# A change to a kernel

A Trainium2 kernel in Tile for eight cores. Each change is traced through the code before it is run; then its result is given, and at the end why.

## The inputs

From the reference program:

~~~python
kernel_name = 'mk_prb_d1_jaxref_r8_3da866'
~~~

The reference program's inputs, by name, type and shape, before any split over the cores:

~~~text
L0_attn_x: bfloat16 [16, 256, 128]
L0_attn_in_proj_w: bfloat16 [4, 384, 128]
L0_attn_in_proj_b: bfloat16 [4, 384]
L0_attn_out_proj_w: bfloat16 [4, 128, 128]
L0_attn_out_proj_b: bfloat16 [4, 128]
L0_attn_ffn1_w: bfloat16 [4, 512, 128]
L0_attn_ffn1_b: bfloat16 [4, 512]
L0_attn_ffn2_w: bfloat16 [4, 128, 512]
L0_attn_ffn2_b: bfloat16 [4, 128]
L0_attn_ln1_w: bfloat16 [4, 128]
L0_attn_ln1_b: bfloat16 [4, 128]
L0_attn_ln2_w: bfloat16 [4, 128]
L0_attn_ln2_b: bfloat16 [4, 128]
L0_attn_final_w: bfloat16 [128]
L0_attn_final_b: bfloat16 [128]
L0_ffn_router_prob: bfloat16 [4, 256, 4]
L0_ffn_norm_w: bfloat16 [128]
L0_ffn_norm_b: bfloat16 [128]
L0_ffn_q_w: bfloat16 [128, 128]
L0_ffn_q_b: bfloat16 [128]
L0_ffn_k_w: bfloat16 [128, 128]
L0_ffn_k_b: bfloat16 [128]
L0_ffn_v_w: bfloat16 [128, 128]
L0_ffn_v_b: bfloat16 [128]
L0_ffn_o_w: bfloat16 [128, 128]
L0_ffn_o_b: bfloat16 [128]
~~~

## The kernel

This version passes the check below. Lines that stand in the diff are not repeated here, as marked.

~~~python
import numpy as np
import ml_dtypes
from concourse import mybir
from concourse.mybir import ActivationFunctionType as AF
from concourse.mybir import AluOpType as ALU
BF = mybir.dt.bfloat16
F32 = mybir.dt.float32
AX = mybir.AxisListType.X
L, D, H, T, NB = 4, 128, 16, 256, 2
EPS = 1e-5
BIG = 1.0e30
def input_shard_spec():
    return {"L0_attn_x": (("core_a", "core_b", "hbm"), None, None)}
def _bf(a):
    return np.asarray(a, np.float32).astype(ml_dtypes.bfloat16)
def _constants():
    c = {}
    p = np.arange(128)
    c["ident"] = np.eye(128)
    km = np.zeros((128, 4, 256))
    for j in range(4):
        km[(p // 8) % 4 == j, j, :] = 1.0
    c["kmask"] = km
    sl = np.zeros((128, 128))
# ... lines 25 to 35 stand in the diff
            hi = _bf(v).astype(np.float64)
            mid = _bf(v - hi).astype(np.float64)
            lo = _bf(v - hi - mid).astype(np.float64)
            for r, part in enumerate((hi, mid, lo)):
                sr[32 * g + r, j] = part
                lc[32 * g + 4 + r, j] = part
            lc[32 * g + j, j] = 1.0
        for j in range(2):
            lcf[32 * g + j, j] = 1.0
    ml = np.zeros((128, 4, 128))
    mlt = np.zeros((128, 4, 128))
    idr = np.zeros((128, 4, 32))
    n = np.arange(128)
    for l in range(32):
        idr[p % 32 == l, :, l] = 1.0
# ... lines 51 to 57 stand in the diff
        a2 = a.reshape(128, -1)
        out[n] = (off, a.shape[1:])
        off += a2.shape[1]
        parts.append(_bf(a2))
    return np.ascontiguousarray(np.concatenate(parts, 1)), out
def kernel(tc, ins, outs):
    nc = tc.nc
    I = {k[3:]: v[tuple(slice(None) for _ in v.shape)] for k, v in ins.items()}
    out = outs[0][:, :, :]
# ... lines 67 to 98 stand in the diff
            if len(shp) == 2:
                v = v.rearrange("p (a b) -> p a b", a=shp[0])
            return v
# ... lines 102 to 399 stand in the diff
                    for kb in range(2):
                        P.matmul(pov[:, qb, h, :], pf[kb][:, h, 128 * qb:128 * qb + 128], vaf[2 * b + kb][:, h, :], start=(kb == 0), stop=(kb == 1))
            rc = sm.tile([128, 2, 8, 1], F32, tag="rcf", name="rcf")
# ... lines 403 to 444 stand in the diff
~~~

## The check

Each version is built for the chip and then run in the instruction-level simulator with its race detector on. The run must end, and the outputs must be finite and agree with the reference within bounds. A version can fail by a data race, a semaphore race, a deadlock, NaN or inf, wrong values, a read of memory that it has not written, or a refusal by the build. The simulator fills memory that was never written with NaN and refuses most reads of bytes that still belong to an earlier tile. Tile gives a tile its slot at its first write; tiles of one tag take their slots in the order in which the code first writes them, while other ready work may be reordered; a deadlock over slots is found when the kernel is built.

## Change 1, to the kernel above

~~~diff
--- before.py
+++ after.py
@@ -25,11 +25,9 @@
     sr = np.zeros((128, 4, 256))
     lc = np.zeros((128, 4, 256))
     lcf = np.zeros((128, 2, 128))
-    m4 = np.zeros((128, 128))
     k = np.arange(256)
     for g in range(4):
         sl[32 * g:32 * g + 3] = 1.0
-        m4[:, 32 * g + 4:32 * g + 7] = 1.0
         for j in range(4):
             slope = np.float64(2.0 ** (-0.5 * (4 * g + j + 1)))
             v = (np.float32(slope) * k).astype(np.float64)
@@ -51,7 +49,7 @@
         for cc in range(4):
             ml[p % 32 == l, cc, :] = np.where(n < 32 * cc + l, -BIG, 0.0)
             mlt[p % 32 == l, cc, :] = np.where(n > 32 * cc + l, -BIG, 0.0)
-    c.update(sl=sl, sr=sr, lc=lc, lcf=lcf, m4=m4, ml=ml, mlt=mlt, idr=idr)
+    c.update(sl=sl, sr=sr, lc=lc, lcf=lcf, ml=ml, mlt=mlt, idr=idr)
     out, off = {}, 0
     parts = []
     for n, a in c.items():
@@ -67,32 +65,85 @@
     V, S, G, P, SY = nc.vector, nc.scalar, nc.gpsimd, nc.tensor, nc.sync
     carr, cofs = _constants()
     ctab = nc.inline_tensor(carr, name="ctab")
-    c32 = np.zeros((128, 130), np.float32)
-    c32[:, :128] = np.eye(128)
+    csel = np.zeros((128, 2), np.float32)
     for j in range(2):
-        c32[(np.arange(128) // 16) % 2 == j, 128 + j] = 1.0
-    ctab32 = nc.inline_tensor(c32, name="ctab32")
+        csel[(np.arange(128) // 16) % 2 == j, j] = 1.0
+    ctab32 = nc.inline_tensor(csel, name="ctab32")
     from contextlib import ExitStack
+    import heapq
     with ExitStack() as es:
         con = es.enter_context(tc.sbuf_pool(name="con", bufs=1))
         wk = es.enter_context(tc.sbuf_pool(name="wk", bufs=2))
-        sm = es.enter_context(tc.sbuf_pool(name="sm", bufs=4))
-        pb = es.enter_context(tc.sbuf_pool(name="pb", bufs=2))
+        sm = es.enter_context(tc.sbuf_pool(name="sm", bufs=3))
+        pb = es.enter_context(tc.sbuf_pool(name="pb", bufs=1))
         ps = es.enter_context(tc.psum_pool(name="ps", bufs=3))
         pt_ = es.enter_context(tc.psum_pool(name="pt", bufs=3))
-        pm = es.enter_context(tc.psum_pool(name="pm", bufs=2))
+        pm = es.enter_context(tc.psum_pool(name="pm", bufs=1))
         def stile():
             return ps.tile([128, 512], F32, tag="s", name="s")
-        def ttile():
-            return pt_.tile([128, 512], F32, tag="t", name="t")
-        def mis(dt=F32):
-            return pm.tile([128, 512 if dt == F32 else 1024], dt, tag="mis", name="mis")
+        def ttile(dt=F32):
+            return pt_.tile([128, 512 if dt == F32 else 1024], dt, tag="t", name="t")
+        def mis(b, dt=F32):
+            return pm.tile([128, 512 if dt == F32 else 1024], dt, tag=f"mis{b}", name="mis")
         xin = con.tile([128, 4, 128], BF, name="xin")
+        ct = con.tile([128, carr.shape[1]], BF, name="ct")
+        vrow = con.tile([128, 128], BF, name="vrow")
+        wnat = [con.tile([128, 12, 128], BF, name=f"wnat{l}") for l in range(L)]
+        wfn = con.tile([128, 4, 128], BF, name="wfn")
+        ct32 = con.tile([128, 2], F32, name="ct32")
+        bc = con.tile([128, 12, 128], BF, name="bc")
+        nA = cofs["sl"][0]
+        V.memset(vrow[:], 0.0)
+        rows, n = {}, 0
+        vec = []
+        for nm, ap in (
+            ("ln1w", I["attn_ln1_w"]), ("ln1b", I["attn_ln1_b"]),
+            ("bi", I["attn_in_proj_b"].rearrange("l (c d) -> (l c) d", d=128)),
+            ("nw", I["ffn_norm_w"].rearrange("(o d) -> o d", o=1)),
+            ("nb", I["ffn_norm_b"].rearrange("(o d) -> o d", o=1)),
+            ("qb", I["ffn_q_b"].rearrange("(o d) -> o d", o=1)),
+            ("ln2w", I["attn_ln2_w"]), ("ln2b", I["attn_ln2_b"]),
+            ("b1", I["attn_ffn1_b"].rearrange("l (c d) -> (l c) d", d=128)),
+        ):
+            rows[nm] = n
+            vec.append((n, ap))
+            n += ap.shape[0]
+        def vload(eng, i):
+            r, ap = vec[i]
+            eng.dma_start(out=vrow[r:r + ap.shape[0], :], in_=ap)
+        def wload(eng, l, part):
+            w = wnat[l]
+            if part == 0:
+                eng.dma_start(out=w[:, 0:3, :], in_=I["attn_in_proj_w"][l].rearrange("(c o) d -> o c d", o=128))
+            elif part == 1:
+                eng.dma_start(out=w[:, 3, :], in_=I["attn_out_proj_w"][l])
+            elif part == 2:
+                eng.dma_start(out=w[:, 4:8, :], in_=I["attn_ffn1_w"][l].rearrange("(c o) d -> o c d", o=128))
+            else:
+                eng.dma_start(out=w[:, 8:12, :], in_=I["attn_ffn2_w"][l].rearrange("o (c d) -> o c d", d=128))
         SY.dma_start(out=xin[:], in_=I["attn_x"].rearrange("b (q p) d -> p (b q) d", p=128))
-        ct = con.tile([128, carr.shape[1]], BF, name="ct")
-        S.dma_start(out=ct[:], in_=ctab[:])
-        ct32 = con.tile([128, 130], F32, name="ct32")
-        S.dma_start(out=ct32[:], in_=ctab32[:])
+        S.dma_start(out=ct[:, 0:nA], in_=ctab[:, 0:nA])
+        wload(SY, 0, 0)
+        vload(S, 0)
+        vload(S, 1)
+        vload(S, 2)
+        for i in range(3, 9):
+            vload(G, i)
+        SY.dma_start(out=wfn[:, 0, :], in_=I["ffn_q_w"])
+        SY.dma_start(out=wfn[:, 1, :], in_=I["ffn_k_w"])
+        S.dma_start(out=ct[:, nA:], in_=ctab[:, nA:])
+        G.dma_start(out=ct32[:], in_=ctab32[:])
+        SY.dma_start(out=wfn[:, 2, :], in_=I["ffn_v_w"])
+        SY.dma_start(out=wfn[:, 3, :], in_=I["ffn_o_w"])
+        for part in (1, 2, 3):
+            wload(SY, 0, part)
+        for i, nm in ((8, "ffn_v_b"), (9, "ffn_o_b"), (10, "attn_final_w"), (11, "attn_final_b")):
+            G.dma_start(out=bc[:, i, :], in_=I[nm].rearrange("(o d) -> o d", o=1).broadcast_to([128, 128]))
+        G.dma_start(out=bc[:, 0:4, :], in_=I["attn_out_proj_b"].unsqueeze(0).broadcast_to([128, 4, 128]))
+        G.dma_start(out=bc[:, 4:8, :], in_=I["attn_ffn2_b"].unsqueeze(0).broadcast_to([128, 4, 128]))
+        for l in range(1, L):
+            for part in range(4):
+                wload(SY, l, part)
         def C(n):
             o, shp = cofs[n]
             v = ct[:, o:o + int(np.prod(shp))]
@@ -102,298 +153,284 @@
         ident = C("ident")
         nhalf = con.tile([128, 4], F32, name="nhalf")
         V.memset(nhalf[:], -0.5)
-        rows = {}
-        vrow = con.tile([128, 128], BF, name="vrow")
-        V.memset(vrow[:], 0.0)
-        n = 0
-        for nm, ap in (
-            ("bi", I["attn_in_proj_b"].rearrange("l (c d) -> (l c) d", d=128)),
-            ("b1", I["attn_ffn1_b"].rearrange("l (c d) -> (l c) d", d=128)),
-            ("ln1w", I["attn_ln1_w"]), ("ln1b", I["attn_ln1_b"]),
-            ("ln2w", I["attn_ln2_w"]), ("ln2b", I["attn_ln2_b"]),
-            ("nw", I["ffn_norm_w"].rearrange("(o d) -> o d", o=1)),
-            ("nb", I["ffn_norm_b"].rearrange("(o d) -> o d", o=1)),
-            ("qb", I["ffn_q_b"].rearrange("(o d) -> o d", o=1)),
-            ("kb", I["ffn_k_b"].rearrange("(o d) -> o d", o=1)),
-        ):
-            r = ap.shape[0]
-            SY.dma_start(out=vrow[n:n + r, :], in_=ap)
-            rows[nm] = n
-            n += r
-        vps = mis(BF)
-        P.transpose(vps[:, :128], vrow[:], ident)
+        m4 = [con.tile([128, 128], BF, name=f"m4_{i}") for i in range(4)]
+        m4f = [con.tile([128, 128], BF, name=f"m4f_{i}") for i in range(4)]
+        va = [con.tile([128, 16, 9], BF, name=f"va{i}") for i in range(4)]
+        vaf = [con.tile([128, 8, 17], BF, name=f"vaf{i}") for i in range(4)]
+        xfT = con.tile([128, 2, 256], BF, name="xfT")
+        oTf = [con.tile([128, 256], BF, name=f"oTf{b}") for b in range(NB)]
+        for i in range(4):
+            V.memset(m4[i][:], 0.0)
+            V.memset(m4[i][:].rearrange("p (g c) -> p g c", g=4)[:, :, 4:7], 1.0)
+            V.memset(va[i][:], 1.0)
+        for i in range(4):
+            V.memset(m4f[i][:], 0.0)
+            V.memset(vaf[i][:], 1.0)
+        V.memset(xfT[:], 0.0)
+        for b in range(NB):
+            V.memset(oTf[b][:], 0.0)
         vcol = con.tile([128, 128], F32, name="vcol")
-        V.tensor_copy(vcol[:], vps[:, :128])
         def col(nm, i=0):
             return vcol[:, rows[nm] + i:rows[nm] + i + 1]
         qs8 = float(8 ** -0.5)
         bqs = con.tile([128, 4], F32, name="bqs")
-        for l in range(L):
-            V.tensor_scalar(bqs[:, l:l + 1], col("bi", 3 * l), qs8, None, ALU.mult)
-        bc = con.tile([128, 16, 128], BF, name="bc")
-        G.dma_start(out=bc[:, 0:4, :], in_=I["attn_in_proj_b"][:, 256:384].unsqueeze(0).broadcast_to([128, 4, 128]))
-        G.dma_start(out=bc[:, 4:8, :], in_=I["attn_out_proj_b"].unsqueeze(0).broadcast_to([128, 4, 128]))
-        G.dma_start(out=bc[:, 8:12, :], in_=I["attn_ffn2_b"].unsqueeze(0).broadcast_to([128, 4, 128]))
-        for i, nm in enumerate(("ffn_v_b", "ffn_o_b", "attn_final_w", "attn_final_b")):
-            G.dma_start(out=bc[:, 12 + i, :], in_=I[nm].rearrange("(o d) -> o d", o=1).broadcast_to([128, 128]))
-        wnat = []
-        for l in range(L):
-            w = con.tile([128, 12, 128], BF, name=f"wnat{l}")
-            SY.dma_start(out=w[:, 0:3, :], in_=I["attn_in_proj_w"][l].rearrange("(c o) d -> o c d", o=128))
-            SY.dma_start(out=w[:, 3, :], in_=I["attn_out_proj_w"][l])
-            SY.dma_start(out=w[:, 4:8, :], in_=I["attn_ffn1_w"][l].rearrange("(c o) d -> o c d", o=128))
-            SY.dma_start(out=w[:, 8:12, :], in_=I["attn_ffn2_w"][l].rearrange("o (c d) -> o c d", d=128))
-            wnat.append(w)
-        wfn = con.tile([128, 4, 128], BF, name="wfn")
-        for i, nm in enumerate(("q", "k", "v", "o")):
-            SY.dma_start(out=wfn[:, i, :], in_=I[f"ffn_{nm}_w"])
-        wT = []
-        def prep_weights(l):
+        bcx = con.tile([128, 4, 128], F32, name="bcx")
+        wT = {}
+        def vec_setup():
+            vps = ttile(BF)
+            P.transpose(vps[:, :128], vrow[:], ident)
+            V.tensor_copy(vcol[:], vps[:, :128])
+            for l in range(L):
+                V.tensor_scalar(bqs[:, l:l + 1], col("bi", 3 * l), qs8, None, ALU.mult)
+        def prep_qkv(l):
             t = con.tile([128, 12, 128], BF, name=f"wT{l}")
+            wT[l] = t
             tv = t[:].rearrange("p a b -> p (a b)")
-            for c0 in (0, 6):
-                pt = mis(BF)
-                for c in range(6):
-                    P.transpose(pt[:, c * 128:(c + 1) * 128], wnat[l][:, c0 + c, :], ident)
-                S.copy(tv[:, c0 * 128:(c0 + 6) * 128], pt[:, 0:768])
-            wT.append(t)
-        m4 = [con.tile([128, 128], BF, name=f"m4_{i}") for i in range(4)]
-        m4f = [con.tile([128, 128], BF, name=f"m4f_{i}") for i in range(4)]
-        va = [con.tile([128, 16, 9], BF, name=f"va{i}") for i in range(4)]
-        vaf = [con.tile([128, 8, 17], BF, name=f"vaf{i}") for i in range(4)]
-        for i in range(4):
-            G.tensor_copy(m4[i][:], C("m4"))
-            G.memset(m4f[i][:], 0.0)
-            G.memset(va[i][:], 1.0)
-            G.memset(vaf[i][:], 1.0)
-        def stats(src, nb):
-            st = sm.tile([128, nb, 6], F32, tag=f"st{nb}", name="st")
-            mv = sm.tile([128, nb, 2], F32, tag=f"mv{nb}", name="mv")
-            rs = sm.tile([128, nb], F32, tag=f"rs{nb}", name="rs")
-            for i in range(nb):
+            pt = ttile(BF)
+            for c in range(3):
+                P.transpose(pt[:, c * 128:(c + 1) * 128], wnat[l][:, c, :], ident)
+            S.copy(tv[:, 0:384], pt[:, 0:384])
+        def prep_rest(l):
+            t = wT[l]
+            tv = t[:].rearrange("p a b -> p (a b)")
+            pt = ttile(BF)
+            for c in range(3, 8):
+                P.transpose(pt[:, (c - 3) * 128:(c - 2) * 128], wnat[l][:, c, :], ident)
+            V.tensor_copy(tv[:, 384:1024], pt[:, 0:640])
+            pt = ttile(BF)
+            for c in range(8, 12):
+                P.transpose(pt[:, (c - 8) * 128:(c - 7) * 128], wnat[l][:, c, :], ident)
+            S.copy(tv[:, 1024:1536], pt[:, 0:512])
+            bvb = wk.tile([128, 128], BF, tag="bvb", name="bvb")
+            G.tensor_copy(bvb[:], col("bi", 3 * l + 2).broadcast_to([128, 128]))
+            pt = ttile()
+            P.matmul(pt[:, 0:128], bvb[:], t[:, 3, :], start=True, stop=True)
+            V.tensor_tensor(bcx[:, l, :], pt[:, 0:128], bc[:, l, :], ALU.add)
+        def stats(src, b):
+            st = sm.tile([128, 2, 6], F32, tag=f"st{b}", name="st")
+            mv = sm.tile([128, 2, 2], F32, tag=f"mv{b}", name="mv")
+            rs = sm.tile([128, 2], F32, tag=f"rs{b}", name="rs")
+            for i in range(2):
                 V.bn_stats(st[:, i, :], src[:, i, :])
-            for i in range(nb):
+            for i in range(2):
                 V.bn_aggr(mv[:, i, :], st[:, i, :])
-            V.tensor_scalar(rs[:], mv[:, :, 1], EPS, None, ALU.add)
-            G.tensor_tensor(rs[:], rs[:], nhalf[:, 0:nb], ALU.pow)
+            G.tensor_scalar(rs[:], mv[:, :, 1], EPS, None, ALU.add)
+            G.tensor_tensor(rs[:], rs[:], nhalf[:, 0:2], ALU.pow)
             return mv, rs
+        def norm_T(src, b, wcol, bcol, tag):
+            mv, rs = stats(src, b)
+            nmr = sm.tile([128, 2], F32, tag=f"nmr{b}", name="nmr")
+            G.scalar_tensor_tensor(nmr[:], mv[:, :, 0], -1.0, rs[:], ALU.mult, ALU.mult)
+            xh = wk.tile([128, 2, 128], BF, tag=f"xh{b}", name="xh")
+            G.tensor_scalar(xh[:, 0, :], src[:, 0, :], rs[:, 0:1], nmr[:, 0:1], ALU.mult, ALU.add)
+            S.activation(xh[:, 1, :], src[:, 1, :], AF.Identity, bias=nmr[:, 1:2], scale=rs[:, 1:2])
+            pt = mis(b, BF)
+            for i in (1, 0):
+                P.transpose(pt[:, i * 128:(i + 1) * 128], xh[:, i, :], ident)
+            xT = wk.tile([128, 256], BF, tag=f"xT{b}", name="xT")
+            V.tensor_scalar(xT[:], pt[:, 0:256], wcol, bcol, ALU.mult, ALU.add)
+            return xT
         x = [con.tile([128, 2, 128], F32, name=f"x{b}") for b in range(NB)]
         base = [con.tile([128, 2, 128], F32, name=f"base{b}") for b in range(NB)]
-        xnf = [con.tile([128, 2, 128], F32, name=f"xnf{b}") for b in range(NB)]
-        for b in range(NB):
+        def input_norm(b):
             xi = xin[:, 2 * b:2 * b + 2, :]
-            mv, rs = stats(xi, 2)
+            mv, rs = stats(xi, b)
             for i in range(2):
                 V.tensor_scalar(x[b][:, i, :], xi[:, i, :], mv[:, i, 0:1], rs[:, i:i + 1], ALU.subtract, ALU.mult)
-        def layer(l):
+        def RG(g):
+            return slice(32 * g, 32 * g + 32)
+        def skew(tiles, dt):
+            n_ = len(tiles)
+            for i in range(n_ + 2):
+                for st in range(3):
+                    if 0 <= i - st < n_:
+                        tiles[i - st][st]()
+                yield dt
+        def layer(b, l):
             W = wT[l]
-            for b in range(NB):
-                mv, rs = stats(x[b], 2)
-                xh = wk.tile([128, 2, 128], BF, tag="xh", name="xh")
-                for i in range(2):
-                    G.tensor_scalar(xh[:, i, :], x[b][:, i, :], mv[:, i, 0:1], rs[:, i:i + 1], ALU.subtract, ALU.mult)
-                xb = wk.tile([128, 2, 128], F32, tag="xb", name="xb")
-                G.tensor_tensor(xb[:], x[b][:], bc[:, 4 + l, :].unsqueeze(1).broadcast_to([128, 2, 128]), ALU.add)
-                pt = mis(BF)
-                for i in range(2):
-                    P.transpose(pt[:, i * 128:(i + 1) * 128], xh[:, i, :], ident)
-                xT = wk.tile([128, 256], BF, tag="xT", name="xT")
-                V.tensor_scalar(xT[:], pt[:, 0:256], col("ln1w", l), col("ln1b", l), ALU.mult, ALU.add)
-                pq = mis()
-                P.matmul(pq[:, 0:256], W[:, 0, :], xT[:], start=True, stop=True)
-                P.matmul(pq[:, 256:512], W[:, 1, :], xT[:], start=True, stop=True)
-                kT = wk.tile([128, 256], BF, tag="kT", name="kT")
-                S.activation(kT[:], pq[:, 256:512], AF.Identity, bias=col("bi", 3 * l + 1))
-                qT = wk.tile([128, 256], BF, tag="qT", name="qT")
-                S.activation(qT[:], pq[:, 0:256], AF.Identity, bias=bqs[:, l:l + 1], scale=qs8)
-                kx = wk.tile([128, 4, 256], BF, tag="kx", name="kx")
-                V.tensor_tensor(kx[:], kT[:].unsqueeze(1).broadcast_to([128, 4, 256]), C("kmask"), ALU.mult)
-                pv = mis()
-                for i in range(2):
-                    P.matmul(pv[:, i * 128:(i + 1) * 128], xT[:, i * 128:(i + 1) * 128], W[:, 2, :], start=True, stop=True)
-                for i in range(2):
-                    V.tensor_tensor(
-                        va[2 * b + i][:, :, 0:8],
-                        pv[:, i * 128:(i + 1) * 128].rearrange("p (h d) -> p h d", h=16),
-                        bc[:, l, :].rearrange("p (h d) -> p h d", h=16), ALU.add)
-                sl, sr, lc, ml, mlt, idr = (C(n_) for n_ in ("sl", "sr", "lc", "ml", "mlt", "idr"))
-                def RG(g):
-                    return slice(32 * g, 32 * g + 32)
-                steps = []
-                def s_tile(qb, g, jj):
-                    r = RG(g)
-                    nj = 4 if qb == 0 else 2
-                    js = slice(nj * jj, nj * jj + nj)
-                    kw = 128 * (qb + 1)
-                    st_ = {}
-                    def main():
-                        st_["t"] = stile()
-                        o = st_["o"] = st_["t"][:].rearrange("p (j k) -> p j k", j=nj)
-                        P.matmul(o, qT[r, 128 * qb:128 * qb + 128], kx[r, js, 0:kw], start=True, stop=False, skip_group_check=True)
-                    def aux():
-                        P.matmul(st_["o"], sl[r, :], sr[r, js, 0:kw], start=False, stop=True, skip_group_check=True)
-                    def mask():
-                        for c in range(4):
-                            P.matmul(st_["o"][:, :, kw - 128 + 32 * c:kw - 96 + 32 * c], ml[r, c, :], idr[r, 0:nj, :], start=False, stop=True, skip_group_check=True)
-                        V.tensor_reduce(m4[2 * b + qb][:, 32 * g + nj * jj:32 * g + nj * jj + nj], st_["o"], AX, ALU.max, negate=True)
-                    return main, aux, mask
-                def t_tile(kb, g, jj):
-                    r = RG(g)
-                    nj = 2 if kb == 0 else 4
-                    q0 = 128 * kb
-                    qw = 256 - q0
-                    st_ = {}
-                    def main():
-                        st_["t"] = ttile()
-                        st_["o"] = st_["t"][:].rearrange("p (j q) -> p j q", j=nj)
-                        for j in range(nj):
-                            P.matmul(st_["o"][:, j, :], kx[r, nj * jj + j, q0:q0 + 128], qT[r, q0:256], start=(j == 0), stop=False, skip_group_check=True)
-                    def aux():
-                        for j in range(nj):
-                            P.matmul(st_["o"][:, j, :], lc[r, nj * jj + j, q0:q0 + 128], R[r, q0:256], start=False, stop=True, skip_group_check=True)
-                    def mask():
-                        for c in range(4):
-                            P.matmul(st_["o"][:, :, 32 * c:32 * c + 32], mlt[r, c, :], idr[r, 0:nj, :], start=False, stop=True, skip_group_check=True)
-                        pk = p0 if kb == 0 else p1
-                        S.activation(pk[:, 4 * g + nj * jj:4 * g + nj * jj + nj, :], st_["o"], AF.Exp)
-                    return main, aux, mask
-                def run(tiles):
-                    n_ = len(tiles)
-                    for i in range(n_ + 2):
-                        for st in range(3):
-                            if 0 <= i - st < n_:
-                                tiles[i - st][st]()
-                run([s_tile(0, g, 0) for g in range(4)] + [s_tile(1, g, jj) for jj in range(2) for g in range(4)])
-                pr = mis(BF)
-                for i in range(2):
-                    P.transpose(pr[:, i * 128:(i + 1) * 128], m4[2 * b + i][:], ident)
-                R = wk.tile([128, 256], BF, tag="R", name="R")
-                V.tensor_copy(R[:], pr[:, 0:256])
-                p0 = pb.tile([128, 16, 256], BF, tag="p0", name="p0")
-                p1 = pb.tile([128, 16, 128], BF, tag="p1", name="p1")
-                run([t_tile(0, g, jj) for jj in range(2) for g in range(4)] + [t_tile(1, g, 0) for g in range(4)])
-                po = mis()
-                pov = po[:, 0:288].rearrange("p (q h d) -> p q h d", q=2, h=16)
-                for h in range(16):
-                    P.matmul(pov[:, 0, h, :], p0[:, h, 0:128], va[2 * b][:, h, :], start=True, stop=True)
-                for h in range(16):
-                    P.matmul(pov[:, 1, h, :], p0[:, h, 128:256], va[2 * b][:, h, :], start=True, stop=False)
-                    P.matmul(pov[:, 1, h, :], p1[:, h, :], va[2 * b + 1][:, h, :], start=False, stop=True)
-                rc = sm.tile([128, 2, 16, 1], F32, tag="rc", name="rc")
-                V.reciprocal(rc[:], pov[:, :, :, 8:9])
-                on = wk.tile([128, 2, 16, 8], BF, tag="on", name="on")
-                V.tensor_tensor(on[:], pov[:, :, :, 0:8], rc[:].broadcast_to([128, 2, 16, 8]), ALU.mult)
-                pt = mis(BF)
-                for i in range(2):
-                    P.transpose(pt[:, i * 128:(i + 1) * 128], on[:, i, :, :].rearrange("p h d -> p (h d)"), ident)
-                oT = wk.tile([128, 256], BF, tag="oT", name="oT")
-                S.copy(oT[:], pt[:, 0:256])
-                pa = mis()
-                for i in range(2):
-                    P.matmul(pa[:, i * 128:(i + 1) * 128], oT[:, i * 128:(i + 1) * 128], W[:, 3, :], start=True, stop=True)
-                V.tensor_tensor(x[b][:], pa[:, 0:256].rearrange("p (a d) -> p a d", a=2), xb[:], ALU.add)
-            for b in range(NB):
-                mv, rs = stats(x[b], 2)
-                xh = wk.tile([128, 2, 128], BF, tag="xh", name="xh2")
-                for i in range(2):
-                    G.tensor_scalar(xh[:, i, :], x[b][:, i, :], mv[:, i, 0:1], rs[:, i:i + 1], ALU.subtract, ALU.mult)
-                xb = wk.tile([128, 2, 128], F32, tag="xb", name="xb2")
-                G.tensor_tensor(xb[:], x[b][:], bc[:, 8 + l, :].unsqueeze(1).broadcast_to([128, 2, 128]), ALU.add)
-                pt = mis(BF)
-                for i in range(2):
-                    P.transpose(pt[:, i * 128:(i + 1) * 128], xh[:, i, :], ident)
-                xT = wk.tile([128, 256], BF, tag="xT", name="xT2")
-                V.tensor_scalar(xT[:], pt[:, 0:256], col("ln2w", l), col("ln2b", l), ALU.mult, ALU.add)
-                hT = wk.tile([128, 4, 256], BF, tag="hT", name="hT")
+            xT = norm_T(x[b], b, col("ln1w", l), col("ln1b", l), "xT")
+            yield 2.2
+            xb = wk.tile([128, 2, 128], F32, tag=f"xb{b}", name="xb")
+            pq = mis(b)
+            P.matmul(pq[:, 256:512], W[:, 1, :], xT[:], start=True, stop=True)
+            P.matmul(pq[:, 0:256], W[:, 0, :], xT[:], start=True, stop=True)
+            kT = wk.tile([128, 256], BF, tag=f"kT{b}", name="kT")
+            S.copy(kT[:], pq[:, 256:512])
+            qT = wk.tile([128, 256], BF, tag=f"qT{b}", name="qT")
+            S.activation(qT[:], pq[:, 0:256], AF.Identity, bias=bqs[:, l:l + 1], scale=qs8)
+            kx = wk.tile([128, 4, 256], BF, tag=f"kx{b}", name="kx")
+            V.tensor_tensor(kx[:], kT[:].unsqueeze(1).broadcast_to([128, 4, 256]), C("kmask"), ALU.mult)
+            yield 1.8
+            sl, sr, lc, ml, mlt, idr = (C(n_) for n_ in ("sl", "sr", "lc", "ml", "mlt", "idr"))
+            def s_tile(qb, g, jj):
+                r = RG(g)
+                nj = 4 if qb == 0 else 2
+                js = slice(nj * jj, nj * jj + nj)
+                kw = 128 * (qb + 1)
+                st_ = {}
+                def main():
+                    st_["t"] = stile()
+                    o = st_["o"] = st_["t"][:].rearrange("p (j k) -> p j k", j=nj)
+                    P.matmul(o, qT[r, 128 * qb:128 * qb + 128], kx[r, js, 0:kw], start=True, stop=False, skip_group_check=True)
+                def aux():
+                    P.matmul(st_["o"], sl[r, :], sr[r, js, 0:kw], start=False, stop=True, skip_group_check=True)
+                def mask():
+                    for c in range(4):
+                        P.matmul(st_["o"][:, :, kw - 128 + 32 * c:kw - 96 + 32 * c], ml[r, c, :], idr[r, 0:nj, :], start=False, stop=True, skip_group_check=True)
+                    V.tensor_reduce(m4[2 * b + qb][:, 32 * g + nj * jj:32 * g + nj * jj + nj], st_["o"], AX, ALU.max, negate=True)
+                return main, aux, mask
+            def t_tile(kb, g, jj):
+                r = RG(g)
+                nj = 2 if kb == 0 else 4
+                q0 = 128 * kb
+                st_ = {}
+                def main():
+                    st_["t"] = ttile()
+                    st_["o"] = st_["t"][:].rearrange("p (j q) -> p j q", j=nj)
+                    for j in range(nj):
+                        P.matmul(st_["o"][:, j, :], kx[r, nj * jj + j, q0:q0 + 128], qT[r, q0:256], start=(j == 0), stop=False, skip_group_check=True)
+                def aux():
+                    for j in range(nj):
+                        P.matmul(st_["o"][:, j, :], lc[r, nj * jj + j, q0:q0 + 128], R[r, q0:256], start=False, stop=True, skip_group_check=True)
+                def mask():
+                    for c in range(4):
+                        P.matmul(st_["o"][:, :, 32 * c:32 * c + 32], mlt[r, c, :], idr[r, 0:nj, :], start=False, stop=True, skip_group_check=True)
+                    pk = p0 if kb == 0 else p1
+                    S.activation(pk[:, 4 * g + nj * jj:4 * g + nj * jj + nj, :], st_["o"], AF.Exp)
+                return main, aux, mask
+            st_ = [s_tile(0, g, 0) for g in range(4)] + [s_tile(1, g, jj) for jj in range(2) for g in range(4)]
+            for k_, dt in enumerate(skew(st_, 0.62)):
+                if k_ == 4:
+                    pv = mis(b)
+                    for i in range(2):
+                        P.matmul(pv[:, i * 128:(i + 1) * 128], xT[:, i * 128:(i + 1) * 128], W[:, 2, :], start=True, stop=True)
+                    for i in range(2):
+                        S.copy(va[2 * b + i][:, :, 0:8], pv[:, i * 128:(i + 1) * 128].rearrange("p (h d) -> p h d", h=16))
+                    G.tensor_tensor(xb[:], x[b][:], bcx[:, l, :].unsqueeze(1).broadcast_to([128, 2, 128]), ALU.add)
+                yield dt
+            pr = mis(b, BF)
+            for i in range(2):
+                P.transpose(pr[:, i * 128:(i + 1) * 128], m4[2 * b + i][:], ident)
+            R = wk.tile([128, 256], BF, tag=f"R{b}", name="R")
+            V.tensor_copy(R[:], pr[:, 0:256])
+            yield 0.8
+            p0 = pb.tile([128, 16, 256], BF, tag=f"p0{b}", name="p0")
+            p1 = pb.tile([128, 16, 128], BF, tag=f"p1{b}", name="p1")
+            yield from skew([t_tile(0, g, jj) for jj in range(2) for g in range(4)] + [t_tile(1, g, 0) for g in range(4)], 0.55)
+            po = mis(b)
+            pov = po[:, 0:288].rearrange("p (q h d) -> p q h d", q=2, h=16)
+            for h in range(16):
+                P.matmul(pov[:, 0, h, :], p0[:, h, 0:128], va[2 * b][:, h, :], start=True, stop=True)
+            for h in range(16):
+                P.matmul(pov[:, 1, h, :], p0[:, h, 128:256], va[2 * b][:, h, :], start=True, stop=False)
+                P.matmul(pov[:, 1, h, :], p1[:, h, :], va[2 * b + 1][:, h, :], start=False, stop=True)
+            rc = sm.tile([128, 2, 16, 1], F32, tag=f"rc{b}", name="rc")
+            V.reciprocal(rc[:], pov[:, :, :, 8:9])
+            on = wk.tile([128, 2, 16, 8], BF, tag=f"on{b}", name="on")
+            V.tensor_tensor(on[:], pov[:, :, :, 0:8], rc[:].broadcast_to([128, 2, 16, 8]), ALU.mult)
+            yield 1.3
+            pt = mis(b, BF)
+            for i in range(2):
+                P.transpose(pt[:, i * 128:(i + 1) * 128], on[:, i, :, :].rearrange("p h d -> p (h d)"), ident)
+            oT = wk.tile([128, 256], BF, tag=f"oT{b}", name="oT")
+            S.copy(oT[:], pt[:, 0:256])
+            pa = mis(b)
+            for i in range(2):
+                P.matmul(pa[:, i * 128:(i + 1) * 128], oT[:, i * 128:(i + 1) * 128], W[:, 3, :], start=True, stop=True)
+            V.tensor_tensor(x[b][:], pa[:, 0:256].rearrange("p (a d) -> p a d", a=2), xb[:], ALU.add)
+            yield 1.5
+            xT2 = norm_T(x[b], b, col("ln2w", l), col("ln2b", l), "xT2")
+            xb2 = wk.tile([128, 2, 128], F32, tag=f"xb{b}", name="xb2")
+            G.tensor_tensor(xb2[:], x[b][:], bc[:, 4 + l, :].unsqueeze(1).broadcast_to([128, 2, 128]), ALU.add)
+            yield 2.2
+            hT = wk.tile([128, 4, 256], BF, tag=f"hT{b}", name="hT")
+            for c in range(4):
+                if c % 2 == 0:
+                    ph = ttile()
+                pc = ph[:, (c % 2) * 256:(c % 2) * 256 + 256]
+                P.matmul(pc, W[:, 4 + c, :], xT2[:], start=True, stop=True)
+                S.activation(hT[:, c, :], pc, AF.Gelu, bias=col("b1", 4 * l + c))
+            yield 1.8
+            py = mis(b)
+            for i in range(2):
                 for c in range(4):
-                    if c % 2 == 0:
-                        ph = ttile()
-                    pc = ph[:, (c % 2) * 256:(c % 2) * 256 + 256]
-                    P.matmul(pc, W[:, 4 + c, :], xT[:], start=True, stop=True)
-                    S.activation(hT[:, c, :], pc, AF.Gelu, bias=col("b1", 4 * l + c))
-                py = mis()
-                for i in range(2):
-                    for c in range(4):
-                        P.matmul(py[:, i * 128:(i + 1) * 128], hT[:, c, i * 128:(i + 1) * 128], W[:, 8 + c, :], start=(c == 0), stop=(c == 3))
-                V.tensor_tensor(x[b][:], py[:, 0:256].rearrange("p (a d) -> p a d", a=2), xb[:], ALU.add)
-        wfT32 = con.tile([128, 2, 128], F32, name="wfT32")
-        wfT = con.tile([128, 2, 128], BF, name="wfT")
-        xfT = con.tile([128, 2, 256], F32, name="xfT")
-        oTf = [con.tile([128, 256], BF, name=f"oTf{b}") for b in range(NB)]
-        qf = con.tile([128, 512], F32, name="qf")
-        kxf = con.tile([128, 2, 512], F32, name="kxf")
-        xfb = con.tile([128, 512], BF, name="xfb")
-        def f_setup():
-            pt = mis(BF)
+                    P.matmul(py[:, i * 128:(i + 1) * 128], hT[:, c, i * 128:(i + 1) * 128], W[:, 8 + c, :], start=(c == 0), stop=(c == 3))
+            V.tensor_tensor(x[b][:], py[:, 0:256].rearrange("p (a d) -> p a d", a=2), xb2[:], ALU.add)
+            yield 1.0
+        wfT = con.tile([128, 4, 128], BF, name="wfT")
+        qf = con.tile([128, 512], BF, name="qf")
+        kxf = con.tile([128, 2, 512], BF, name="kxf")
+        def f_weights():
+            pt = ttile(BF)
             for c in range(4):
                 P.transpose(pt[:, c * 128:(c + 1) * 128], wfn[:, c, :], ident)
-            V.tensor_copy(wfT32[:], pt[:, 0:256].rearrange("p (a b) -> p a b", a=2))
-            V.tensor_copy(wfT[:], pt[:, 256:512].rearrange("p (a b) -> p a b", a=2))
-            G.memset(xfT[:], 0.0)
-            for b in range(NB):
-                G.memset(oTf[b][:], 0.0)
-            px = mis()
-            for b in range(NB):
-                mv, rs = stats(x[b], 2)
-                for i in range(2):
-                    G.tensor_scalar(xnf[b][:, i, :], x[b][:, i, :], mv[:, i, 0:1], rs[:, i:i + 1], ALU.subtract, ALU.mult)
-                G.tensor_tensor(base[b][:], x[b][:], xin[:, 2 * b:2 * b + 2, :], ALU.add)
-                G.tensor_tensor(base[b][:], base[b][:], bc[:, 15, :].unsqueeze(1).broadcast_to([128, 2, 128]), ALU.add)
-                for e in range(4):
-                    m = 128 >> e
-                    pp = slice(64 * (e % 2), 64 * (e % 2) + 64)
-                    V.tensor_tensor(base[b][pp, e // 2, 0:m], base[b][pp, e // 2, 0:m], bc[pp, 13, 0:m], ALU.add)
-                for i in range(2):
-                    P.transpose(px[:, (2 * b + i) * 128:(2 * b + i + 1) * 128], xnf[b][:, i, :], ct32[:, 0:128])
-            pxv = px[:].rearrange("p (b t) -> p b t", b=2)
+            V.tensor_copy(wfT[:].rearrange("p a b -> p (a b)"), pt[:, 0:512])
+        def f_branch(b):
+            t0 = 256 * b
+            lcf = C("lcf")
+            mv, rs = stats(x[b], b)
+            xnf = wk.tile([128, 2, 128], BF, tag="xnf", name="xnf")
+            for i in range(2):
+                V.tensor_scalar(xnf[:, i, :], x[b][:, i, :], mv[:, i, 0:1], rs[:, i:i + 1], ALU.subtract, ALU.mult)
+            G.tensor_tensor(base[b][:], x[b][:], xin[:, 2 * b:2 * b + 2, :], ALU.add)
+            G.tensor_tensor(base[b][:], base[b][:], bc[:, 11, :].unsqueeze(1).broadcast_to([128, 2, 128]), ALU.add)
+            for e in range(4):
+                m = 128 >> e
+                pp = slice(64 * (e % 2), 64 * (e % 2) + 64)
+                G.tensor_tensor(base[b][pp, e // 2, 0:m], base[b][pp, e // 2, 0:m], bc[pp, 9, 0:m], ALU.add)
+            yield 2.0
+            px = ttile(BF)
+            for i in range(2):
+                P.transpose(px[:, i * 128:(i + 1) * 128], xnf[:, i, :], ident)
             for e in range(4):
                 m = 128 >> e
                 ts_ = slice(64 * e, 64 * e + 64)
-                V.tensor_scalar(xfT[0:m, :, ts_], pxv[0:m, :, ts_], col("nw")[0:m, :], col("nb")[0:m, :], ALU.mult, ALU.add)
-            xf2 = xfT[:].rearrange("p b t -> p (b t)")
-            V.tensor_copy(xfb[:], xf2)
-            pq = mis()
-            P.matmul(pq[:], wfT32[:, 0, :], xf2, start=True, stop=True)
-            V.tensor_scalar(qf[:], pq[:], col("qb"), float(128 ** -0.5), ALU.add, ALU.mult)
-            pk = mis()
-            P.matmul(pk[:], wfT32[:, 1, :], xf2, start=True, stop=True)
+                V.tensor_scalar(xfT[0:m, b, ts_], px[0:m, ts_], col("nw")[0:m, :], col("nb")[0:m, :], ALU.mult, ALU.add)
+            yield 1.2
+            pq = ttile()
+            P.matmul(pq[:, 0:256], wfT[:, 0, :], xfT[:, b, :], start=True, stop=True)
+            P.matmul(pq[:, 256:512], wfT[:, 1, :], xfT[:, b, :], start=True, stop=True)
+            V.tensor_scalar(qf[:, t0:t0 + 256], pq[:, 0:256], col("qb"), float(128 ** -0.5), ALU.add, ALU.mult)
             for j in range(2):
-                V.tensor_scalar(kxf[:, j, :], pk[:], col("kb"), ct32[:, 128 + j:129 + j], ALU.add, ALU.mult)
-            pv = mis()
-            for i in range(4):
-                P.matmul(pv[:, i * 128:(i + 1) * 128], xfb[:, i * 128:(i + 1) * 128], wfT[:, 0, :], start=True, stop=True)
-            for i in range(4):
+                S.activation(kxf[:, j, t0:t0 + 256], pq[:, 256:512], AF.Copy, scale=ct32[:, j:j + 1])
+            pv = ttile()
+            for i in range(2):
+                P.matmul(pv[:, i * 128:(i + 1) * 128], xfT[:, b, i * 128:(i + 1) * 128], wfT[:, 2, :], start=True, stop=True)
+            for i in range(2):
                 V.tensor_tensor(
-                    vaf[i][:, :, 0:16], pv[:, i * 128:(i + 1) * 128].rearrange("p (h d) -> p h d", h=8),
-                    bc[:, 12, :].rearrange("p (h d) -> p h d", h=8), ALU.add)
-        def f_attn(b):
-            lcf = C("lcf")
-            t0 = 256 * b
+                    vaf[2 * b + i][:, :, 0:16], pv[:, i * 128:(i + 1) * 128].rearrange("p (h d) -> p h d", h=8),
+                    bc[:, 8, :].rearrange("p (h d) -> p h d", h=8), ALU.add)
+            yield 1.5
             for qb in range(2):
                 for g in range(4):
                     t = stile()
-                    r = slice(32 * g, 32 * g + 32)
+                    r = RG(g)
                     o = t[:].rearrange("p (j k) -> p j k", j=2)
                     P.matmul(o, qf[r, t0 + 128 * qb:t0 + 128 * qb + 128], kxf[r, :, t0:t0 + 256], start=True, stop=True)
                     V.tensor_reduce(m4f[2 * b + qb][:, 32 * g:32 * g + 2], o, AX, ALU.max, negate=True)
-            pr = mis(BF)
+                    yield 0.6
+            pr = ttile(BF)
             for i in range(2):
                 P.transpose(pr[:, i * 128:(i + 1) * 128], m4f[2 * b + i][:], ident)
             R = wk.tile([128, 256], BF, tag="Rf", name="Rf")
             V.tensor_copy(R[:], pr[:, 0:256])
+            yield 0.8
             pf = []
             for kb in range(2):
                 pk = pb.tile([128, 8, 256], BF, tag=f"pf{kb}", name="pf")
                 pf.append(pk)
                 for g in range(4):
                     t = ttile()
-                    r = slice(32 * g, 32 * g + 32)
+                    r = RG(g)
                     for j in range(2):
                         o = t[:, j * 256:j * 256 + 256]
                         P.matmul(o, kxf[r, j, t0 + 128 * kb:t0 + 128 * kb + 128], qf[r, t0:t0 + 256], start=(j == 0), stop=False, skip_group_check=True)
+                    for j in range(2):
+                        o = t[:, j * 256:j * 256 + 256]
                         P.matmul(o, lcf[r, j, :], R[r, :], start=False, stop=True, skip_group_check=True)
                     S.activation(pk[:, 2 * g:2 * g + 2, :], t[:].rearrange("p (j k) -> p j k", j=2), AF.Exp)
-            po = mis()
+                    yield 0.55
+            po = ttile()
             pov = po[:, 0:272].rearrange("p (q h d) -> p q h d", q=2, h=8)
             for qb in range(2):
                 for h in range(8):
@@ -403,42 +440,77 @@
             V.reciprocal(rc[:], pov[:, :, :, 16:17])
             on = wk.tile([128, 2, 8, 16], BF, tag="onf", name="onf")
             V.tensor_tensor(on[:], pov[:, :, :, 0:16], rc[:].broadcast_to([128, 2, 8, 16]), ALU.mult)
-            pt = mis(BF)
+            yield 1.3
+            pt = ttile(BF)
             for i in range(2):
                 P.transpose(pt[:, i * 128:(i + 1) * 128], on[:, i, :, :].rearrange("p h d -> p (h d)"), ident)
             for e in range(4):
                 m = 128 >> e
                 V.tensor_copy(oTf[b][0:m, 64 * e:64 * e + 64], pt[0:m, 64 * e:64 * e + 64])
-            pa = mis()
-            for i in range(2):
-                P.matmul(pa[:, i * 128:(i + 1) * 128], oTf[b][:, i * 128:(i + 1) * 128], wfT[:, 1, :], start=True, stop=True)
+            pa = ttile()
+            for i in range(2):
+                P.matmul(pa[:, i * 128:(i + 1) * 128], oTf[b][:, i * 128:(i + 1) * 128], wfT[:, 3, :], start=True, stop=True)
             for e in range(4):
                 m = 128 >> e
                 pp = slice(64 * (e % 2), 64 * (e % 2) + 64)
                 o = (e // 2) * 128
                 V.tensor_tensor(base[b][pp, e // 2, 0:m], pa[pp, o:o + m], base[b][pp, e // 2, 0:m], ALU.add)
-        prep_weights(0)
-        f_setup()
-        layer(0)
-        for l in range(1, L):
-            prep_weights(l)
-            if l <= 2:
-                f_attn(l - 1)
-            layer(l)
-        mine = con.tile([128, 4, 128], BF, name="mine")
-        for b in range(NB):
-            mv, rs = stats(x[b], 2)
-            xh = wk.tile([128, 2, 128], F32, tag="xfin", name="xfin")
-            for i in range(2):
-                V.tensor_scalar(xh[:, i, :], x[b][:, i, :], mv[:, i, 0:1], rs[:, i:i + 1], ALU.subtract, ALU.mult)
-            V.tensor_tensor(xh[:], xh[:], bc[:, 14, :].unsqueeze(1).broadcast_to([128, 2, 128]), ALU.mult)
-            V.tensor_tensor(mine[:, 2 * b:2 * b + 2, :], xh[:], base[b][:], ALU.add)
-        every = con.tile([128, 8, 512], BF, name="every")
-        with tc.collective(replica_groups=[list(range(8))], shared_outs=[every[:]], sems=1) as cc:
-            (recv,) = cc.sems
-            inc = cc.remote_dma_broadcast_einops(every[:], mine[:].rearrange("p a d -> p (a d)"), remote_sem=recv, repeat="R p f -> S p R f")
-            cc.wait_inc(recv, inc, acquire=[every[:]])
-        ov = out.rearrange("(r b) (q p) d -> p r (b q) d", r=8, p=128)
-        ev = every[:].rearrange("p r (k d) -> p r k d", d=128)
-        SY.dma_start(out=ov[:, 0:4], in_=ev[:, 0:4])
-        S.dma_start(out=ov[:, 4:8], in_=ev[:, 4:8])
+            yield 1.5
+        every = [con.tile([128, 8, 256], BF, name=f"every{b}") for b in range(NB)]
+        ov = out.rearrange("(r b) (q p) d -> b p r q d", r=8, p=128)
+        def finish(b):
+            mv, rs = stats(x[b], b)
+            mine = con.tile([128, 2, 128], BF, name=f"mine{b}")
+            xc = wk.tile([128, 2, 128], F32, tag="xfin", name="xfin")
+            for i in range(2):
+                V.scalar_tensor_tensor(xc[:, i, :], x[b][:, i, :], mv[:, i, 0:1], bc[:, 10, :], ALU.subtract, ALU.mult)
+            for i in range(2):
+                V.scalar_tensor_tensor(mine[:, i, :], xc[:, i, :], rs[:, i:i + 1], base[b][:, i, :], ALU.mult, ALU.add)
+            with tc.collective(replica_groups=[list(range(8))], shared_outs=[every[b][:]], sems=1) as cc:
+                (recv,) = cc.sems
+                inc = cc.remote_dma_broadcast_einops(every[b][:], mine[:].rearrange("p a d -> p (a d)"), remote_sem=recv, repeat="R p f -> S p R f")
+                cc.wait_inc(recv, inc, acquire=[every[b][:]])
+            ev = every[b][:].rearrange("p r (k d) -> p r k d", d=128)
+            SY.dma_start(out=ov[b, :, 0:4], in_=ev[:, 0:4])
+            S.dma_start(out=ov[b, :, 4:8], in_=ev[:, 4:8])
+            yield 8
+        def stream0():
+            input_norm(0)
+            yield 1.5
+            prep_qkv(0)
+            vec_setup()
+            yield 1.0
+            for l in range(L):
+                k_ = 0
+                for dt in layer(0, l):
+                    k_ += 1
+                    if l == 0 and k_ == 8:
+                        prep_rest(0)
+                    if l + 1 < L and k_ == 18:
+                        prep_qkv(l + 1)
+                    if l + 1 < L and k_ == 22:
+                        prep_rest(l + 1)
+                    yield dt
+            yield from finish(0)
+        def stream1():
+            yield 1.0
+            input_norm(1)
+            yield 1.5
+            f_weights()
+            yield 1.0
+            yield from f_branch(1)
+            for l in range(L):
+                yield from layer(1, l)
+            yield from finish(1)
+        def stream2():
+            yield 30.0
+            for dt in f_branch(0):
+                yield dt * 2.5
+        heap = [(0.0, i, s) for i, s in enumerate((stream0(), stream1(), stream2()))]
+        heapq.heapify(heap)
+        while heap:
+            t, i, s = heapq.heappop(heap)
+            try:
+                heapq.heappush(heap, (t + next(s), i, s))
+            except StopIteration:
+                pass
~~~

### Trace

1. The diff, hunk by hunk.
   - `_constants`: `m4` leaves the constant table.
   - Setup: `ct32` shrinks to [128, 2]. Pools become `sm` 3, `pb` 1 and `pm` 1 with tags `mis0`/`mis1`. All loads move to the front, and `vrow`, `bc` and `rows` are renumbered.
   - Preparation: `prep_weights` splits into `prep_qkv` and `prep_rest`. A new tile `bcx` [128, 4, 128] F32 appears.
   - `layer`: becomes a per-batch generator. The K bias is dropped and the V bias is folded into `bcx`.
   - FFN branch: `f_setup` and `f_attn` merge into `f_branch(b)`, with BF operands.
   - Tail: two collectives, and three generators merged through `heap`.

2. PSUM banks: `ps` 3 + `pt` 3 + `mis0` 1 + `mis1` 1 = 8, and each tile is 2 KiB. That matches the 8 banks per partition that the Trainium skill's PSUM page gives.

3. SBUF growth: `pb` goes from 2·(8192+4096+4096+4096) = 40960 bytes to 2·(8192+4096)+2·4096 = 32768. `every` stays at 8192 in total, and `bcx` adds 2048. Nothing here approaches a limit.

4. Table offsets: `c` is filled in the order `ident` (128), `kmask` (1024), `sl`, and so on, so `nA` = 1152. The two DMAs into `ct` meet there and cover it. `m4` is now built by `V.memset(m4[i][:], 0.0)` and ones in columns 4:7 of each 32, the old constant's columns. The reduces write columns 0 to 3 only.

5. Vector rows: `ln1w` 0–3, `ln1b` 4–7, `bi` 8–19, `nw` 20, `nb` 21, `qb` 22, `ln2w` 23–26, `ln2b` 27–30, `b1` 31–46. `col("bi", 3 * l + 2)` is the V bias of layer l. `"kb"` has no reader left.

6. Is dropping the K bias sound? It adds q·bk, constant over the keys of one query, and softmax removes it. The maxima in `m4` and the scores in `t_tile` both use the same unbiased `kx`. The V bias passes through softmax weights that sum to 1, so `bvb` times `W[:, 3, :]` plus the output bias is the right row for `bcx`. The algebra closes.

7. Slots of tag `t`: two streams in `skew` can together hold more than three tiles in code order. Take A0, B0, A1 in the slots and B1 next. A0's `aux` needs `R`, its `mask` needs `mlt`, and its Exp writes `p0`; none of these needs B1. Such ready work can be placed ahead of B1's first write and frees A0. The `s` tiles follow the same pattern. `mis0` and `mis1` each serve one stream, with every tile read before the next is written. No cycle is found.

8. Row tiles: each score tile of tags `s` and `t` takes all its matmuls from one `r = RG(g)`, so two row tiles never write one of these live banks. In f_branch the two `start=True` halves of `pq` cover disjoint columns, and neither accumulates further, so clearing the bits does no harm.

9. Operands: `G.tensor_copy(bvb[:], ...)` reads `vcol` in SBUF. The `bcx` add has one PSUM input and one SBUF input on V. The new G operations in `stats` and `norm_T` touch only SBUF tiles. No PSUM operand is on G.

10. Who writes `bcx[:, 0, :]` before its first read? The only writer is in `prep_rest`: `V.tensor_tensor(bcx[:, l, :], pt[:, 0:128], bc[:, l, :], ALU.add)`. For l = 0 the only call is in `stream0`, under `if l == 0 and k_ == 8`. The reader is in `layer`, under `if k_ == 4`: `G.tensor_tensor(xb[:], x[b][:], bcx[:, l, :]...)`. The two `k_` are different counters, so the yields need counting.
    - Outer 1: `yield 2.2`.
    - Outer 2: `yield 1.8`.
    - Outer 3: skew index 0.
    - Outer 4, 5, 6: skew indices 1, 2, 3.
    - Outer 7: skew index 4. The body runs `pv`, the two `S.copy`, then the `xb` add, and only then yields.
    - Outer 8: skew index 5. After this one, `prep_rest(0)` runs.
   The `xb` add of layer 0, batch 0 is therefore traced one trip before the first write of `bcx[:, 0, :]`.

11. Can another stream have written it earlier? `stream1` calls `input_norm`, `f_weights`, `f_branch(1)`, `layer(1, l)` and `finish(1)`. `stream2` calls only `f_branch(0)`. Neither calls `prep_rest`, and `bcx` has no memset. In heap time the read is at 2.5 + 2.2 + 1.8 + 4·0.62 = 8.98, and the write is at 6.5 + 6·0.62 = 10.22, or at 9.60 if placed with its trip: the call runs immediately when trip 8 returns, at 6.5 + 5·0.62 = 9.60. So 9.60 is the right time. Either way the read is first.

12. Could reordering rescue it? Dependencies are taken from the traced accesses. The read comes first and the later write is a write after it, so a scheduler must keep the write behind the read. `bcx` has not even had its first write when `xb` reads it. This is certain on every schedule.

13. For l = 1, `prep_rest(1)` runs at outer 22 of layer 0, well before layer 1 reads `bcx[:, 1, :]`. `layer(1, 0)` starts near 21, after 9.60. Only batch 0, layer 0 is hit.

14. Which `x[0]` does `f_branch(0)` read? The old `f_setup()` ran before `layer(0)`. Now `stream2` resumes at 30.0. In `stream0` the score skew ends at 6.5 + 14·0.62 = 15.18, the `t` skew runs from 15.98 to 23.68, and the attention add to `x[b]` is traced at 24.98. The MLP add comes at 30.48. So `stats(x[b], b)` and `base[0]` at 30.0 use `x[0]` with layer 0's attention already added, while `f_branch(1)` still gets the normalized input. That is a second fault, giving finite wrong values for batch 0 by itself.

15. Tail: `finish(0)` comes near 118 and reads `base[0]`, which `stream2` finishes near 70. Each collective has its own `every[b]` and `mine{b}`, and the order is the same on every core. Nothing in the printed lines breaks it.

16. Ranking: the read of `bcx[:, 0, :]` before any write is met first and is certain. The late `x[0]` in `f_branch(0)` would only show at the output comparison. NaN from the unwritten bytes would be a consequence of the first fault. The forecast is a failure by reading memory never written.

Verdict before the run: it reads memory that it has not written, or goes out of bounds (chance of passing: 3 in 100).

### Result

The version was refused by the build.

~~~text
ValueError: I-266: Engine Pool is invalid for TensorScalarPtr instruction. Must be DVE. A scalar_tensor_tensor runs only on the Vector engine (DVE), and the compiler refuses the program. Use nc.vector.scalar_tensor_tensor
~~~

## Trying a fix

The message says that Pool was given a `scalar_tensor_tensor`, named TensorScalarPtr, which only the Vector engine runs. The line is `G.scalar_tensor_tensor(nmr[:], mv[:, :, 0], -1.0, rs[:], ...)` in `norm_T`, added by the change. Step 9 looked at the memory of the operands, not at the operation. The two such calls in `finish` already use `V`. A repair can move this call to `V`; its operands and its product stay the same. The refusal came before any run, so two faults of the trace still stand behind it. By step 10, `bcx[:, 0, :]` is read in trip 7 and written after trip 8, so `prep_rest(0)` by trip 6 would cure it. By step 14, `f_branch(0)` at 30.0 reads `x[0]` after the attention add at 24.98, so an earlier start would cure it.

~~~diff
--- before.py
+++ after.py
@@ -221,5 +221,5 @@
             mv, rs = stats(src, b)
             nmr = sm.tile([128, 2], F32, tag=f"nmr{b}", name="nmr")
-            G.scalar_tensor_tensor(nmr[:], mv[:, :, 0], -1.0, rs[:], ALU.mult, ALU.mult)
+            V.scalar_tensor_tensor(nmr[:], mv[:, :, 0], -1.0, rs[:], ALU.mult, ALU.mult)
             xh = wk.tile([128, 2, 128], BF, tag=f"xh{b}", name="xh")
             G.tensor_scalar(xh[:, 0, :], src[:, 0, :], rs[:, 0:1], nmr[:, 0:1], ALU.mult, ALU.add)
@@ -485,5 +485,5 @@
                 for dt in layer(0, l):
                     k_ += 1
-                    if l == 0 and k_ == 8:
+                    if l == 0 and k_ == 6:
                         prep_rest(0)
                     if l + 1 < L and k_ == 18:
@@ -504,5 +504,5 @@
             yield from finish(1)
         def stream2():
-            yield 30.0
+            yield 20.0
             for dt in f_branch(0):
                 yield dt * 2.5
~~~

The Vector engine accepts the call. After trip 6 `vcol` and `wT[0]` exist, and `bcx[:, 0, :]` is written before its read in trip 7. At 20.0 `x[0]` is normalized and not yet updated; `f_branch(1)` traced its last use of the `pf` tiles at 18.2, so those single slots do not interleave. The new risk is the changed interleaving of tag `t`, whose three slots serve all streams, and another refusal or a rounding bound not yet reached. Passing is likelier than not. Chance of passing: 66 in 100.

The patched version was refused by the build.

~~~text
ValueError: Unable to balance aps with more than 3 dims for APs out and every0_219 with shapes [128, 4, 2, 128] and [128, 8, 1, 128]; aps [[128, 128], [65536, 4], [16384, 2], [1, 128]] and [[2048, 128], [128, 8], [1, 1], [1, 128]]
Generated at kernel.py:474
ant_traceback:   File "test.py", line 543, in test_kernel
_ret = kernel(tc, ins, outs)
File "kernel.py", line 514, in kernel
heapq.heappush(heap, (t + next(s), i, s))
File "kernel.py", line 494, in stream0
yield from finish(0)
File "kernel.py", line 474, in finish
SY.dma_start(out=ov[b, :, 0:4], in_=ev[:, 0:4])
[cut]
~~~

### A second try, on top of the first

The first refusal is gone and another shows that it hid: the whole trace up to `finish(0)` now builds. The message, which is cut, says that the store `SY.dma_start(out=ov[b, :, 0:4], in_=ev[:, 0:4])` needs more than 3 dims. Its output pairs are partition 128, `r` with step 65536 and count 4, `q` with step 16384 and count 2, and `d` with step 1. Before the change `(b q)` gave 4 rows of step 16384, and 4·16384 = 65536, so `r` joined them in one dim. One batch covers 2·16384 = 32768 only, so `r` and `q` stay apart. The change's split of the output by batch set this off. A repair can give each DMA one `q`; partition, `r` and `d` are then 3 dims on both sides. The twin store on `S` can take the same.

~~~diff
--- before.py
+++ after.py
@@ -472,6 +472,7 @@
                 cc.wait_inc(recv, inc, acquire=[every[b][:]])
             ev = every[b][:].rearrange("p r (k d) -> p r k d", d=128)
-            SY.dma_start(out=ov[b, :, 0:4], in_=ev[:, 0:4])
-            S.dma_start(out=ov[b, :, 4:8], in_=ev[:, 4:8])
+            for q in range(2):
+                SY.dma_start(out=ov[b, :, 0:4, q], in_=ev[:, 0:4, q])
+                S.dma_start(out=ov[b, :, 4:8, q], in_=ev[:, 4:8, q])
             yield 8
         def stream0():
~~~

Each store is now [128, 4, 128]: steps 128, 65536 and 1 in `out`, and 2048, 256 and 1 in `every`. Two batches, two `q` and two halves make 8 stores that cover each output row once, and all still wait for the batch's count on `every[b]`. The trace of `finish(0)` went through up to this line, and the second batch is built alike. Left open are slot order over the merged streams, the second collective, and the bounds with BF operands in the FFN branch. Chance of passing: 70 in 100.

The patched version passed the check.

The run confirms that the patched version builds and that its outputs agree; it was not run on a chip. The move to `V` and the split stores cure the two refusals. The moves to trip 6 and `yield 20.0` cure what steps 10 and 14 found by reading; no run tested either alone. Each batch's output now takes four DMAs instead of two, and `f_branch(0)` starts 10 units earlier in the merge. `prep_rest(0)` at any trip from 1 to 6 would also precede the read.

## Why change 1 failed

Two rules decide the refusals, and both come from the messages: a `scalar_tensor_tensor` belongs on the Vector engine whatever its operands hold, and a DMA that still needs more than 3 dims, after merging and with its two sides matched to each other, cannot be built.

Before the change no printed line issued a `scalar_tensor_tensor` on `G`, and each store took both batches at once, so its rows merged. Pool's `G.tensor_scalar` with pointer scalars stays in the patched version, so the first refusal is not about pointer scalars as such.

Two more rules stand behind the other edits. A tile's first write has to be traced before its read, because Tile takes its dependencies in program order. A reader that needs the old value of `x[0]` has to be traced before the add that replaces it.

On a chip. The build refuses this version, so no program exists and nothing reaches a chip.

The trace in hindsight. Step 9 fell short. Its sentence "The new G operations in `stats` and `norm_T` touch only SBUF tiles" is true, but it checks memory alone and does not ask whether Pool accepts each instruction. The engine prefix and the method name show the fault, to a reader who knows the rule.

Step 15 fell short too. It found nothing in the tail to break and did not count the dims of the new stores `out=ov[b, :, 0:4]`.

Step 16 ranked a runtime read first, though a build refusal comes before any run.

The orders found in steps 10 and 14 hold: the `xb` add is traced at 8.98 and `prep_rest(0)` at 9.60 (the 10.22 in step 11 was its own slip), and `f_branch(0)` at 30.0 follows the attention add at 24.98. Neither effect was run, since the version did not build before both were mended. The patched version has neither fault.

To carry over. When a change adds an instruction on Pool, check that Pool accepts that instruction as well as that its operands lie in SBUF; a `scalar_tensor_tensor` belongs on the Vector engine. When a change splits a store, count again the dims that no longer merge.
